# Gated token-fusion block with layer norms, convolution and an int8 product

A Trainium2 kernel in raw Bass, and a series of changes to it. Each change is traced through the code, then its result is given.

The kernel treats B images as `GROUPS` blocks of 256 tokens and, after token weighting, as `ITEMS` blocks of image and text rows, three per image. PE runs the matmuls and transposes into PSUM banks such as `h_ps`, `xt_ps`, `qt_ps`, `uvg_ps` and `acc_ps`; ACT and DVE evacuate, normalise and scale them; Pool computes powers, rounds, gates and issues the casting and accumulating loads. Each of these four walks `for place in range(PLACES)` and does the work that `GROUP_AT`, `ITEM_AT`, `TXT_AT` and `RHS_AT` set at that place, so the tables fix its program order. Semaphores, mostly one increment per group or item, order the engines against each other and guard the reuse of buffer slots and banks.

## The inputs

The reference program's inputs, by name, type and shape:

~~~text
x: float32 [4, 512, 256, 4]
txt: float32 [4, 77, 256]
L0_tok_weight: float32 [256, 4]
L0_tok_weighted_sum: float32 [256, 256]
L0_attn_gate_w1: float32 [256, 64]
L0_attn_gate_b1: float32 [64]
L0_attn_gate_w2: float32 [64, 32]
L0_attn_gate_b2: float32 [32]
L0_attn_U_w: float32 [256, 32]
L0_attn_V_w: float32 [256, 32]
L0_attn_conv_w: float32 [256, 3]
L0_attn_out_w: float32 [32, 256]
L0_attn_out_b: float32 [256]
L0_ffn_rhs: float32 [256, 256]
~~~

## The kernel

This version passes the check below. Parts that the changes do not touch are left out, as marked.

~~~python
from contextlib import ExitStack
import concourse.bass as bass
from concourse import mybir
P = 128
F32 = mybir.dt.float32
F32R = mybir.dt.float32r
BF16 = mybir.dt.bfloat16
I16 = mybir.dt.int16
ALU = mybir.AluOpType
ACT = mybir.ActivationFunctionType
AX_X = mybir.AxisListType.X
LN_EPS = 1e-5
INT8_MAX = 127.0
SCALE_FLOOR = 1e-12
ROUND = 12582912.0
LOW_ZERO = 16384.0
STEP = 16
GROUP_AT = dict(
    stats=(2, 7, 14, 25, 32, 43, 53, 60),
    rstd=(0, 4, 9, 16, 23, 32, 40, 47),
    norm=(4, 13, 23, 36, 45, 60, 71, 79),
    turn=(193, 322, 433, 593, 674, 817, 1009, 1017),
    move=(6, 16, 26, 38, 50, 62, 76, 82),
    hidden=(225, 369, 465, 625, 753, 849, 1012, 1021),
    relu=(11, 20, 34, 41, 57, 65, 81, 84),
    sums=(9, 16, 26, 34, 48, 52, 62, 67),
    gates=(-1, 371, -1, 641, -1, 881, -1, 1023),
    sigmoid=(-1, 21, -1, 44, -1, 67, -1, 86),
    gated=(-1, 10, -1, 24, -1, 39, -1, 54),
    high=(24, 25, 46, 48, 69, 70, 89, 90),
    low=(19, 20, 36, 38, 54, 57, 69, 72),
    mid=(8, 19, 27, 40, 58, 63, 78, 83),
    tap0=(10, 15, 23, 33, 45, 50),
    tap2=(11, 18, 27, 35, 49, 51),
    chip_high0=(-1, 1, 5),
    chip_high1=(-1, 2, 7),
    chip_low0=(-1, 1, 5),
    chip_low1=(-1, 3, 8),
    cast=(-1, -1, -1, 1, 3, 8, 15, 22),
    negate0=(-1, -1, -1, 10, 17, 29, 43, 59),
    add0=(-1, -1, -1, 5, 7, 14, 27, 33),
    negate1=(-1, -1, -1, 14, 22, 35, 49, 61),
    add1=(-1, -1, -1, 6, 11, 17, 28, 35),
)
ITEM_AT = dict(
    put=(-1, -1, 33, -1, -1, 56, -1, -1, 75, -1, -1, 93),
    conv=(449, 451, 561, 689, 690, 755, 929, 1015, 1019, 1024, 1028, 1031),
    mix=(450, 452, 577, 691, 694, 756, 930, 1016, 1020, 1025, 1029, 1034),
    stats=(21, 22, 29, 39, 40, 46, 56, 64, 65, 71, 76, 79),
    rstd=(12, 13, 26, 36, 37, 38, 46, 56, 58, 60, 67, 68),
    centre=(28, 31, 37, 51, 53, 64, 72, 85, 87, 94, 98, 101),
    keep=(30, 32, 39, 52, 54, 66, 74, 91, 92, 96, 100, 102),
    scale=(28, 30, 31, 41, 44, 58, 59, 68, 70, 74, 78, 81),
    round=(18, 21, 25, 31, 44, 45, 50, 55, 61, 62, 66, 70),
    lscale=(19, 20, 29, 42, 43, 48, 53, 57, 59, 65, 69, 71),
    turn=(626, 673, 693, 754, 1010, 1014, 1022, 1026, 1032, 1037, 1041, 1045),
    ints=(42, 47, 55, 73, 77, 80, 88, 95, 97, 99, 103, 104),
    product=(657, 692, 757, 1011, 1013, 1018, 1027, 1030, 1035, 1039, 1043, 1046),
    out=(37, 42, 47, 61, 63, 66, 73, 75, 77, 80, 82, 83),
    fin=(30, 34, 41, 49, 51, 52, 63, 64),
)
TXT_AT = dict(turn=289, hidden=321, gates=337, stats=4, uv=13, norm=9, move=12, relu=15,
              sigmoid=18, rstd=2)
RHS_AT = dict(turn=370, low=0, round=12, out=17, fold=24, fold_low=55, high=0, fold_high=68)
DIAG_AT = 3
WARM_AT = {1033: 1, 1036: 1, 1038: 1, 1040: 2, 1042: 2, 1044: 2, 1047: 5, 1048: 7, 1049: 2, 1050: 1, 1051:
           1, 1052: 1}
FIN_ON_DVE = 8
PLAIN = 1
BY_DMA = 3
RING = 3
X_SLOTS = 3
WARM_FIRST = 4
def early_fusion_kernel(nc, x0, x, ws, wt, txt, par, rhs, out, B, HI, T, D, ND, GH, R):
    CB = D // P
    KC = CB * ND
    L = HI + T
    PAIR = 2 * P
    HALVES = HI // PAIR
    GROUPS = B * HALVES
    ITEMS_PER_B = HALVES + 1
    ITEMS = B * ITEMS_PER_B
    TB = B * T
    assert HALVES == 2 and CB == 2 and KC == 8 and ND == 4 and GH + 2 * R == P
    C_WCAT = 0
    C_CONV = C_WCAT + CB * P
    C_OUTB = C_CONV + CB * 3
# ... lines 88 to 90 left out
    C_OUTW = C_W2 + P
    PAR = C_OUTW + D
    def item(j):
        b, i = divmod(j, ITEMS_PER_B)
        return b, i, (2 if i < HALVES else 1), (P if i < HALVES else T)
    LAST = ITEMS - ITEMS_PER_B
    TAPS_ON_PE = GROUPS - HALVES
    PLACES = max(max(places) for table in (GROUP_AT, ITEM_AT) for places in table.values()) + 1
    def groups(place, stage):
        return [g for g, at in enumerate(GROUP_AT[stage]) if at == place]
    def items(place, stage):
        return [j for j, at in enumerate(ITEM_AT[stage]) if at == place]
    RANGES = [(0, PAIR - 1), (PAIR - 1, L)]
    GLOB_RANGES = [(0, PAIR), (PAIR, L)]
    with ExitStack() as ctx:
        def sb(name, shape, dt=F32):
            return ctx.enter_context(nc.sbuf_tensor(name, shape, dt))
        def sem(name):
            return ctx.enter_context(nc.semaphore(name))
# ... lines 110 to 144 left out
        glob3 = sb("glob3", [3 * R, 2, L], F32R)
        outw3 = sb("outw3", [3 * R, D], F32R)
        stats2 = sb("stats2", [P, ITEMS, 2, 9])
        mv2 = sb("mv2", [P, ITEMS, 2, 2])
        rstd2 = sb("rstd2", [P, ITEMS, 2])
        amax = sb("amax", [P, ITEMS, 2])
        nstep = sb("nstep", [P, ITEMS, 2])
        lscale = sb("lscale", [P, ITEMS, 2])
        qmul = sb("qmul", [P, ITEMS, 2])
        xc = sb("xc", [P, 4, 2, D])
        v = sb("v", [P, 2, 2, D])
        qT = sb("qT", [P, 2, CB, PAIR], BF16)
        tmp = sb("tmp", [P, 2, 2, D])
        fin = sb("fin", [P, 4, 2, D])
        rmax = sb("rmax", [P, CB])
        rscale = sb("rscale", [P, CB])
        rinv = sb("rinv", [P, CB])
# ... lines 162 to 168 left out
        def bank(name):
            return ctx.enter_context(nc.psum_tensor(name, [P, 512], F32))
# ... lines 171 to 175 left out
        def h_of(g):
            return h_ps[g % 4][:, :].rearrange("p (t c) -> p t c", t=2)
        def h_item(j):
            b, i, _, _ = item(j)
            if i == HALVES and b == B - 2:
                return h_of(HALVES * b)
            if i == HALVES and b == B - 1:
                return h_of(HALVES * b - 1)
            return h_of(HALVES * b + min(i, HALVES - 1))
        def wait_fin(eng, j):
            if j < FIN_ON_DVE:
                eng.wait_ge(fin_pool, j + 1)
            else:
                eng.wait_ge(fin_dve, j - FIN_ON_DVE + 1)
        x_flat = x_sb[:, :, :, :].rearrange("p s k t -> p (s k t)")
        h2 = x_flat[:, X_SLOTS * KC * PAIR - 4 * 2 * D:].rearrange("p (n t d) -> p n t d", n=4, t=2)
        SRHS = X_SLOTS * KC * PAIR - 4 * 2 * D - CB * D
        srhs = x_flat[:, SRHS:SRHS + CB * D].rearrange("p (c d) -> p c d", c=CB)
        xt_v = xt_ps[:, :].rearrange("p (c t) -> p c t", c=CB)
        qt_v = qt_ps[:, :].rearrange("p (c t) -> p c t", c=CB)
        q16_v = qt_ps[:, 0:D].bitcast(BF16).rearrange("p (c t) -> p c t", c=CB)
        v_low = v[:, :, :, :].bitcast(BF16).rearrange("p n t (d h) -> p n t d h", h=2)
        acc_v = acc_ps[:, :].rearrange("p (t c) -> p t c", t=2)
        wcat = par_sb[:, C_WCAT:C_CONV].rearrange("p (c m) -> p c m", c=CB)
        conv_in = par_sb[:, C_CONV:C_OUTB].rearrange("p (c k) -> p c k", c=CB)
        conv = conv_minus
        outb = par_sb[:, C_OUTB:C_B1]
        b1 = par_sb[0:GH, C_B1:C_B1 + 1]
        b2 = par_sb[0:HALVES * R, C_B2:C_B2 + 1]
        w2 = par_sb[:, C_W2:C_OUTW]
        outw = par_sb[0:R, C_OUTW:PAR]
        HID, URO, VRO = slice(0, GH), slice(GH, GH + R), slice(GH + R, P)
        LOADS = [(0, 1, 2, 4, 6, KC), (0, KC // 2, KC)] + [(0, KC // 2, KC)] * (GROUPS - 2)
# ... lines 209 to 217 left out
        ident_zero = sem("ident_zero")
        ident_ready = sem("ident_ready")
        ident16_ready = sem("ident16_ready")
        ones_ready = sem("ones_ready")
        edges_ready = sem("edges_ready")
        txt_cleared = sem("txt_cleared")
        eps_ready = sem("eps_ready")
        minus_ready = sem("minus_ready")
        conv_minus_ready = sem("conv_minus_ready")
        w_tok_ready = sem("w_tok_ready")
        w_high_ready = sem("w_high_ready")
        w_low_ready = sem("w_low_ready")
        high_loaded = [[sem(f"high_loaded{r}_{n}") for n in range(2)] for r in range(RING)]
# ... lines 231 to 289 left out
        def load_x(eng, g, n):
            k = slice(LOADS[g][n], LOADS[g][n + 1])
            src = x[g - 1, :, k, :] if g else x0[k, :, :].rearrange("k p t -> p k t")
            eng.dma_start(x_sb[:, g % X_SLOTS, k, :], src).then_inc(x_loaded[g][n], 16)
        HALF_KC = [slice(0, KC // 2), slice(KC // 2, KC)]
        def turn_of(g):
            return 16 * ((g - BY_DMA) // RING + 1)
# ... lines 297 to 318 left out
        def _(pool):
            steps = [0]
            def then_wait(ins):
                steps[0] += 1
                ins.then_inc(pool_step, 1)
                pool.wait_ge(pool_step, steps[0])
# ... lines 325 to 329 left out
            def rsqrt(out_ap, var_ap, done):
                nc.gpsimd.tensor_tensor(out_ap, var_ap, exponent[0:out_ap.shape[0], 0:out_ap.shape[1]],
                                        ALU.pow).then_inc(done, 1)
            def coefficients(rows, first, n, done):
                rows, which = slice(0, rows), slice(first, first + n)
                nc.gpsimd.tensor_tensor(coef1[rows, which, :], mv1[rows, which, 0:3:2],
                                        rstd1[rows, which, :].broadcast_to([rows.stop, n, 2]),
                                        ALU.mult).then_inc(done, 1)
            def gated(g):
                b = g // HALVES
                if b >= 2:
                    pool.wait_ge(glob_high, 2 * HALVES * (b - 1))
                    pool.wait_ge(glob_low, HALVES * (b - 1))
                pool.wait_ge(gate_ready, b + 1)
                pool.wait_ge(us_ready, HALVES * (b + 1))
                nc.gpsimd.tensor_tensor(glob[:, b % 2, 0:PAIR], gate[:, b % 2, :], us[:, b % 2, :],
                                        ALU.mult).then_inc(glob_ready, 1)
                if b == 0:
                    pool.wait_ge(txt_gate, 1)
                    pool.wait_ge(txt_cleared, 1)
                pool.wait_ge(us_txt_ready, b + 1)
                nc.gpsimd.tensor_tensor(glob[:, b % 2, PAIR:PAIR + T], gate_txt[:, b * T:(b + 1) * T],
                                        us_txt[:, b % 2, :], ALU.mult).then_inc(glob_ready, 1)
            def load_high(g):
                if g == BY_DMA:
                    pool.wait_ge(x_loaded[BY_DMA - 1][-1], 16)
                if g >= PLAIN + RING:
                    pool.wait_ge(tok_done, g - RING + 1)
                for n, k in enumerate(HALF_KC):
                    nc.gpsimd.dma_start(x_high[:, g % RING, k, :], x[g - 1, :, k, :]).then_inc(high_loaded[g % RING][n],
                                                                                            16)
            def add_x(g, n):
                pool.wait_ge(negated[n], g - BY_DMA + 1)
                nc.gpsimd.dma_start(x_low[:, g % RING, HALF_KC[n], :], x[g - 1, :, HALF_KC[n], :],
                                    accum_op=ALU.add).then_inc(low_ready[g % RING][n], 16)
            for place in range(PLACES):
                for g in groups(place, "cast"):
# ... lines 367 to 371 left out
                if place == TXT_AT["rstd"]:
                    pool.wait_ge(txt_var, 1)
                    rsqrt(rstd1[0:T, 2 * GROUPS:2 * GROUPS + B, 0], mv1[0:T, 2 * GROUPS:2 * GROUPS + B, 1], txt_rstd)
                    pool.wait_ge(minus_ready, 1)
                    pool.wait_ge(txt_rstd, 1)
                    coefficients(T, 2 * GROUPS, B, txt_coef)
                for g in groups(place, "rstd"):
                    pool.wait_ge(var1_ready, g + 1)
                    rsqrt(rstd1[:, 2 * g:2 * g + 2, 0], mv1[:, 2 * g:2 * g + 2, 1], rstd1_ready)
                    if g == 0:
                        pool.wait_ge(minus_ready, 1)
                    pool.wait_ge(rstd1_ready, g + 1)
                    coefficients(P, 2 * g, 2, coef1_ready)
                for j in items(place, "rstd"):
                    _, _, nt, rows = item(j)
                    pool.wait_ge(var2_ready, j + 1)
                    rsqrt(rstd2[0:rows, j, 0:nt], mv2[0:rows, j, 0:nt, 1], rstd2_ready)
                for j in items(place, "lscale"):
                    _, _, nt, rows = item(j)
                    pool.wait_ge(qmul_ready, j + 1)
                    pool.wait_ge(rstd2_ready, j + 1)
                    nc.gpsimd.tensor_tensor(lscale[0:rows, j, 0:nt], nstep[0:rows, j, 0:nt], rstd2[0:rows, j, 0:nt],
                                            ALU.mult).then_inc(lscale_ready, 1)
                for j in items(place, "round"):
                    _, _, nt, rows = item(j)
                    pool.wait_ge(qmul_ready, j + 1)
                    if j >= 2:
                        pool.wait_ge(qt_done, j - 1)
                    for t in range(nt):
                        last = nc.gpsimd.tensor_scalar(v[0:rows, j % 2, t, :], xc[0:rows, j % 4, t, :],
                                                       qmul[0:rows, j, t:t + 1], ROUND + LOW_ZERO,
                                                       ALU.mult, ALU.add)
                    last.then_inc(v_ready, 1)
                for g in groups(place, "gated"):
                    gated(g)
                for j in items(place, "fin"):
                    if j < FIN_ON_DVE:
                        _, _, nt, rows = item(j)
                        pool.wait_ge(acc_read, j + 1)
                        pool.wait_ge(h2_ready, j + 1)
                        if j >= 4:
                            pool.wait_ge(out_stored[j % 4], 16 * (j // 4))
                        nc.gpsimd.tensor_tensor(fin[0:rows, j % 4, 0:nt, :], tmp[0:rows, j % 2, 0:nt, :],
                                                h2[0:rows, j % 4, 0:nt, :], ALU.add).then_inc(fin_pool, 1)
        @block.scalar
        def _(act):
            act.dma_start(wt_sb[:, :], wt).then_inc(wt_loaded, 16)
            for c in range(CB):
                act.dma_start(ws_sb[:, c, :], ws[:, c, :]).then_inc(ws_loaded[c], 16)
            act.wait_ge(x_loaded[0][-1], 16)
            act.wait_ge(ones_ready, 1)
            nc.scalar.activation(warm[:, :], ones[:, 0:1], ACT.Sigmoid).then_inc(warm_done, 1)
# ... lines 424 to 434 left out
            def split_high():
                for k in HALF_KC:
                    act.wait_ge(w_tok_ready, k.stop)
                    nc.scalar.activation(w_high[:, k, :], w_tok[:, k, :], ACT.Copy).then_inc(w_high_ready, 1)
            def chip_high(g, n):
                act.wait_ge(x_loaded[g][n], 16)
                if g - RING >= PLAIN:
                    act.wait_ge(tok_done, g - RING + 1)
                nc.scalar.activation(x_high[:, g % RING, HALF_KC[n], :], x_sb[:, g % X_SLOTS, HALF_KC[n], :],
                                     ACT.Copy).then_inc(chip_high_ready[n], 1)
            def rhs_fold_high():
                act.wait_ge(srhs_ready, 1)
                nc.scalar.activation(srhs_high[:, :, :], srhs[:, :, :], ACT.Copy).then_inc(srhs_rounded, 1)
            def negate(g, n):
                act.wait_ge(high_loaded[g % RING][n], turn_of(g))
                if g >= PLAIN + RING:
                    act.wait_ge(tok_done, g - RING + 1)
                nc.scalar.activation(x_low[:, g % RING, HALF_KC[n], :], x_high[:, g % RING, HALF_KC[n], :], ACT.Copy,
                                     scale=-1.0).then_inc(negated[n], 1)
            def txt_norm():
                act.wait_ge(txt_coef, 1)
                for b in range(B):
                    n = 2 * GROUPS + b
                    last = nc.scalar.activation(xn_txt[:, b, :], txt_sb[:, b, :], ACT.Identity,
                                                scale=coef1[0:T, n, 1:2], bias=coef1[0:T, n, 0:1])
                last.then_inc(txt_normed, 1)
            def txt_move():
                act.wait_ge(txt_turned, 1)
                for c, ps in enumerate((acc_ps, qt_ps)):
                    nc.scalar.activation(xnT[:, c, :, 1 + HI:1 + L],
                                         ps[:, 0:TB].rearrange("p (b t) -> p b t", b=B),
                                         ACT.Copy).then_inc(txt_xnT, 1)
            def txt_relu():
                act.wait_ge(txt_uvg, 1)
                act.wait_ge(par_loaded, 16)
                nc.scalar.activation(hid_txt[:, :], uvg_ps[HID, 0:TB], ACT.Relu, scale=-1.0, bias=b1).then_inc(txt_hid, 1)
            def outw_split():
                act.wait_ge(par_loaded, 16)
                for n in (0, 1):
                    nc.scalar.activation(outw3[n * R:(n + 1) * R, :], outw, ACT.Copy).then_inc(outw_high, 1)
            def txt_sigmoid():
                act.wait_ge(txt_gate_ps, 1)
                nc.scalar.activation(gate_txt[R:2 * R, :], uvg_ps[0:R, 0:TB], ACT.Sigmoid,
                                     bias=b2[0:R, :]).then_inc(txt_gate, 1)
            def put_txt(b):
                j = ITEMS_PER_B * b + HALVES
                act.wait_ge(h2_ready, j if b < B - 2 else j - 1 if b < B - 1 else LAST - 1)
                nc.scalar.activation(h_item(j)[0:T, 0, :], txt_sb[:, b, :], ACT.Copy).then_inc(txt_put, 1)
# ... lines 483 to 493 left out
            for place in range(PLACES):
# ... lines 495 to 506 left out
                for g in groups(place, "sigmoid"):
# ... lines 508 to 511 left out
                    nc.scalar.activation(gate[:, b % 2, :], xt_ps[0:HALVES * R, 0:PAIR], ACT.Sigmoid,
                                         bias=b2).then_inc(gate_ready, 1)
                for g in groups(place, "high"):
                    b, half = divmod(g, HALVES)
                    lo, hi = GLOB_RANGES[half]
                    act.wait_ge(glob_ready, 2 * b + half + 1)
                    if b >= 2:
                        act.wait_ge(mix_done, ITEMS_PER_B * (b - 1))
                    for n in (half, 2):
                        nc.scalar.activation(glob3[n * R:(n + 1) * R, b % 2, lo:hi],
                                             glob[half * R:(half + 1) * R, b % 2, 0:hi - lo],
                                             ACT.Copy).then_inc(glob_high, 1)
                for j in items(place, "ints"):
                    _, _, nt, rows = item(j)
                    act.wait_ge(qt_done, j + 1)
                    if j >= 2:
                        act.wait_ge(acc_done, j - 1)
                    dst = qT if j < FIN_ON_DVE else qT_wide
                    nc.scalar.activation(dst[:, j % 2, :, 0:nt * rows], q16_v[:, :, 0:nt * rows].bitcast(I16),
                                         ACT.Copy, bias=-LOW_ZERO).then_inc(qT_ready, 1)
                for g in groups(place, "norm"):
                    act.wait_ge(coef1_ready, g + 1)
                    if g >= 2:
                        act.wait_ge(xt_done, g - 1)
                    for t in range(2):
                        last = nc.scalar.activation(xn[:, g % 2, t, :], h_of(g)[:, t, :], ACT.Identity,
                                                    scale=coef1[:, 2 * g + t, 1:2], bias=coef1[:, 2 * g + t, 0:1])
                    last.then_inc(xn_ready, 1)
                for j in items(place, "centre"):
                    _, _, nt, rows = item(j)
                    act.wait_ge(var2_ready, j + 1)
                    if j >= 4:
                        act.wait_ge(v_ready, j - 3)
                    for t in range(nt):
                        last = nc.scalar.activation(xc[0:rows, j % 4, t, :], h_item(j)[0:rows, t, :],
                                                    ACT.Identity, scale=-1.0, bias=mv2[0:rows, j, t, 0:1])
                    last.then_inc(xc_ready, 1)
                for j in items(place, "keep"):
                    _, _, nt, rows = item(j)
                    act.wait_ge(var2_ready, j + 1)
                    if j >= 4:
                        wait_fin(act, j - 4)
                    nc.scalar.activation(h2[0:rows, j % 4, 0:nt, :], h_item(j)[0:rows, 0:nt, :],
                                         ACT.Copy).then_inc(h2_ready, 1)
                if place == TXT_AT["norm"]:
                    txt_norm()
# ... lines 558 to 583 left out
        def _(dve):
            steps = [0]
            def then_wait(ins):
                steps[0] += 1
                ins.then_inc(dve_step, 1)
                dve.wait_ge(dve_step, steps[0])
            nc.vector.memset(ones[:, :], 1.0).then_inc(ones_ready, 1)
            nc.vector.memset(xnT[:, :, :, 0:1], 0.0)
            nc.vector.memset(xnT[:, :, :, L + 1:L + 2], 0.0).then_inc(edges_ready, 1)
            nc.vector.memset(us_txt[0:R, :, :], 0.0)
            nc.vector.memset(gate_txt[0:R, :], 0.0).then_inc(txt_cleared, 1)
            nc.vector.memset(mv1[:, :, 2:3], -1.0).then_inc(minus_ready, 1)
            nc.vector.memset(stats1[:, :, 6:8], 0.0)
            nc.vector.memset(stats2[:, :, :, 6:8], 0.0)
            nc.vector.memset(stats1[:, :, 8:9], D * LN_EPS)
            nc.vector.memset(stats2[:, :, :, 8:9], D * LN_EPS).then_inc(eps_ready, 1)
            dve.wait_ge(eps_ready, 1)
            for kc in range(KC):
                c, d = divmod(kc, ND)
                if d == 0:
                    dve.wait_ge(ws_loaded[c], 16)
                if c == 0:
                    dve.wait_ge(wt_spread, d + 1)
                nc.vector.tensor_tensor(w_tok[:, kc, :], ws_sb[:, c, :], wt_ps[d], ALU.mult).then_inc(w_tok_ready, 1)
            def statistics(stats, mv, src, nt, rows, done):
                for t in range(nt):
                    last = nc.vector.bn_stats(stats[0:rows, t, 0:6], src(t))
                then_wait(last)
                for t in range(nt):
                    last = nc.vector.bn_aggr(mv[0:rows, t, 0:2], stats[0:rows, t, :])
                last.then_inc(done, 1)
            TX = 2 * GROUPS
            def txt_stats():
                dve.wait_ge(txt_loaded, 16)
                statistics(stats1[:, TX:TX + B, :], mv1[:, TX:TX + B, :], lambda b: txt_sb[:, b, :], B, T, txt_var)
            def split_low():
                for n, k in enumerate(HALF_KC):
                    dve.wait_ge(w_high_ready, n + 1)
                    nc.vector.tensor_tensor(w_low[:, k, :], w_tok[:, k, :], w_high[:, k, :].bitcast(F32),
                                            ALU.subtract).then_inc(w_low_ready, 1)
            def chip_low(g, n):
                dve.wait_ge(chip_high_ready[n], g - PLAIN + 1)
                nc.vector.tensor_tensor(x_low[:, g % RING, HALF_KC[n], :], x_sb[:, g % X_SLOTS, HALF_KC[n], :],
                                        x_high[:, g % RING, HALF_KC[n], :].bitcast(F32),
                                        ALU.subtract).then_inc(chip_low_ready[n], 1)
            def rhs_round():
                dve.wait_ge(rhs_loaded, 16)
                then_wait(nc.vector.tensor_reduce(rmax[:, :], rhs_sb[:, :, :], AX_X, ALU.max,
                                                  apply_absolute_value=True))
                then_wait(nc.vector.tensor_scalar(rscale[:, :], rmax[:, :], SCALE_FLOOR, 1.0 / INT8_MAX,
                                                  ALU.max, ALU.mult))
                then_wait(nc.vector.reciprocal(rinv[:, :], rscale[:, :]))
                for c in range(CB):
                    last = nc.vector.tensor_scalar(vr[:, c, :], rhs_sb[:, c, :], rinv[:, c:c + 1], ROUND, ALU.mult,
                                                   ALU.add)
                last.then_inc(rhs_rounded, 1)
            def outw_low():
                dve.wait_ge(outw_high, 2)
                nc.vector.tensor_tensor(outw3[2 * R:3 * R, :], outw, outw3[0:R, :].bitcast(F32), ALU.subtract)
            def txt_uv_out():
                dve.wait_ge(txt_uvg, 1)
                nc.vector.tensor_copy(u_txt[VRO, :], uvg_ps[URO, 0:TB])
                for b in range(B):
                    at = slice(b * T, (b + 1) * T)
                    last = nc.vector.tensor_tensor_scan(sum_txt[VRO, at], ones[VRO, 0:T], uvg_ps[VRO, at], 0.0,
                                                        ALU.mult, ALU.add)
                last.then_inc(txt_uv, 1)
            def rhs_out():
                dve.wait_ge(rhs_turned, 1)
                nc.vector.tensor_scalar(qrhs[:, :, :], qt_v, -ROUND, None, ALU.add)
                nc.vector.tensor_scalar(rs_row[:, :], acc_ps[:, 0:D], -1.0, None,
                                        ALU.mult).then_inc(rhs_ready, 1)
            def rhs_fold():
                dve.wait_ge(rhs_ready, 1)
                for c in range(CB):
                    last = nc.vector.tensor_tensor(srhs[:, c, :], qrhs[:, c, :], rs_row[:, :], ALU.mult)
                last.then_inc(srhs_ready, 1)
            def rhs_fold_low():
                dve.wait_ge(srhs_rounded, 1)
                nc.vector.tensor_tensor(srhs_low[:, :, :], srhs[:, :, :], srhs_high[:, :, :].bitcast(F32),
                                        ALU.subtract).then_inc(srhs_split, 1)
            def scan(b, start, n, vsrc):
                first = csum[VRO, b % 2, start - 1:start] if start else 0.0
                then_wait(nc.vector.tensor_tensor_scan(csum[VRO, b % 2, start:start + n], ones[VRO, 0:n], vsrc,
                                                       first, ALU.mult, ALU.add))
            def conv_tap(g, tap):
                b, half = divmod(g, HALVES)
                lo, hi = RANGES[half]
                for c in range(CB):
                    if tap == 0:
                        dve.wait_ge(conv_start, CB * g + c + 1)
                    else:
                        dve.wait_ge(conv_tap0, CB * g + c + 1)
# ... lines 677 to 680 left out
            for place in range(PLACES):
                for g in groups(place, "stats"):
                    dve.wait_ge(tok_done, g + 1)
                    statistics(stats1[:, 2 * g:2 * g + 2, :], mv1[:, 2 * g:2 * g + 2, :],
                               lambda t: h_of(g)[:, t, :], 2, P, var1_ready)
                for j in items(place, "stats"):
                    _, _, nt, rows = item(j)
                    dve.wait_ge(mix_done, j + 1)
                    statistics(stats2[:, j, :, :], mv2[:, j, :, :], lambda t: h_item(j)[0:rows, t, :], nt, rows,
                               var2_ready)
                for g in groups(place, "low"):
                    b, half = divmod(g, HALVES)
                    lo, hi = GLOB_RANGES[half]
                    if g == 0:
                        outw_low()
                    dve.wait_ge(glob_high, 2 * g + 1)
                    own, other = slice(half * R, (half + 1) * R), slice((1 - half) * R, (2 - half) * R)
                    nc.vector.tensor_tensor(glob3[other, b % 2, lo:hi], glob[own, b % 2, 0:hi - lo],
                                            glob3[own, b % 2, lo:hi].bitcast(F32), ALU.subtract).then_inc(glob_low, 1)
                for j in items(place, "scale"):
                    _, _, nt, rows = item(j)
                    a, am, qm = (z[0:rows, j, 0:nt] for z in (amax, nstep, qmul))
                    dve.wait_ge(xc_ready, j + 1)
                    then_wait(nc.vector.tensor_reduce(a, xc[0:rows, j % 4, 0:nt, :], AX_X, ALU.max,
                                                      apply_absolute_value=True))
                    then_wait(nc.vector.tensor_scalar(am, a, SCALE_FLOOR * LN_EPS ** 0.5, -1.0 / INT8_MAX,
                                                      ALU.max, ALU.mult))
                    nc.vector.reciprocal(qm, am).then_inc(qmul_ready, 1)
                for g in groups(place, "sums"):
                    b, half = divmod(g, HALVES)
                    dve.wait_ge(uvg_done, g + 1)
                    scan(b, half * PAIR, PAIR, uvg_ps[VRO, 0:PAIR])
                    if b >= 2:
                        dve.wait_ge(glob_ready, 2 * (b - 2) + half + 1)
                    nc.vector.tensor_tensor(us[half * R:(half + 1) * R, b % 2, :], uvg_ps[URO, 0:PAIR],
                                            csum[VRO, b % 2, half * PAIR:(half + 1) * PAIR],
                                            ALU.mult).then_inc(us_ready, 1)
                    if half == HALVES - 1:
                        nc.vector.scalar_tensor_tensor(out=us_txt[R:2 * R, b % 2, :], in0=sum_txt[VRO, b * T:(b + 1) * T],
                                                       scalar=csum[VRO, b % 2, HI - 1:HI],
                                                       in1=u_txt[VRO, b * T:(b + 1) * T], op0=ALU.add,
                                                       op1=ALU.mult).then_inc(us_txt_ready, 1)
                for j in items(place, "out"):
                    _, _, nt, rows = item(j)
                    dve.wait_ge(lscale_ready, j + 1)
                    dve.wait_ge(acc_done, j + 1)
                    if j >= FIN_ON_DVE:
                        dve.wait_ge(h2_ready, j + 1)
                        dve.wait_ge(out_stored[j % 4], 16 * (j // 4))
                        for t in range(nt):
                            last = nc.vector.scalar_tensor_tensor(out=fin[0:rows, j % 4, t, :],
                                                                  in0=acc_v[0:rows, t, :],
                                                                  scalar=lscale[0:rows, j, t:t + 1],
                                                                  in1=h2[0:rows, j % 4, t, :], op0=ALU.mult,
                                                                  op1=ALU.add)
                        last.then_inc(fin_dve, 1)
                        continue
                    if j >= 2:
                        wait_fin(dve, j - 2)
                    for t in range(nt):
                        last = nc.vector.scalar_tensor_tensor(out=tmp[0:rows, j % 2, t, :],
                                                              in0=acc_v[0:rows, t, :],
                                                              scalar=lscale[0:rows, j, t:t + 1],
                                                              in1=rs_row[0:rows, :], op0=ALU.mult, op1=ALU.mult)
                    last.then_inc(acc_read, 1)
                for g in groups(place, "tap0"):
                    if g < TAPS_ON_PE:
                        conv_tap(g, 0)
# ... lines 749 to 770 left out
        def _(pe):
            def tok(g, kc):
                if g < PLAIN and kc in LOADS[g]:
                    pe.wait_ge(x_loaded[g][LOADS[g].index(kc)], 16)
                if g == 0:
                    pe.wait_ge(w_tok_ready, kc + 1)
                if g >= 4 and kc == 0:
                    b, half = divmod(g - 4, HALVES)
                    pe.wait_ge(h2_ready, ITEMS_PER_B * b + (half + 1 if half < HALVES - 1 else half + 2))
                if g < PLAIN:
                    for t in range(2):
                        last = nc.tensor.matmul(h_of(g)[:, t, :], x_sb[:, g % X_SLOTS, kc, t * P:(t + 1) * P], w_tok[:, kc, :],
                                                start=(kc == 0 and t == 0), stop=(kc == KC - 1),
                                                skip_group_check=True)
                else:
                    half_kc = kc // (KC // 2)
                    if kc % (KC // 2) == 0 and g < BY_DMA:
                        pe.wait_ge(chip_high_ready[half_kc], g - PLAIN + 1)
                        pe.wait_ge(chip_low_ready[half_kc], g - PLAIN + 1)
                    elif kc % (KC // 2) == 0:
                        pe.wait_ge(high_loaded[g % RING][half_kc], turn_of(g))
                        pe.wait_ge(low_ready[g % RING][half_kc], turn_of(g))
                    if g == PLAIN and kc == 0:
                        pe.wait_ge(w_high_ready, 2)
                        pe.wait_ge(w_low_ready, 2)
                    for t in range(2):
                        at = slice(t * P, (t + 1) * P)
                        nc.tensor.matmul(h_of(g)[:, t, :], x_high[:, g % RING, kc, at], w_high[:, kc, :],
                                         start=(kc == 0 and t == 0), stop=False, skip_group_check=True)
                        nc.tensor.matmul(h_of(g)[:, t, :], x_high[:, g % RING, kc, at], w_low[:, kc, :],
                                         start=False, stop=False, skip_group_check=True)
                        last = nc.tensor.matmul(h_of(g)[:, t, :], x_low[:, g % RING, kc, at], w_high[:, kc, :],
                                                start=False, stop=(kc == KC - 1), skip_group_check=True)
                if kc == KC - 1:
                    last.then_inc(tok_done, 1)
            def txt_turn():
                pe.wait_ge(ident_ready, 1)
                pe.wait_ge(txt_normed, 1)
                for c, ps in enumerate((acc_ps, qt_ps)):
                    for b in range(B):
                        last = nc.tensor.transpose(ps[:, b * T:(b + 1) * T], xn_txt[:, b, c * P:(c + 1) * P],
                                                   ident[0:T, 0:T])
                last.then_inc(txt_turned, 1)
            def txt_hidden():
                pe.wait_ge(txt_xnT, 2)
                pe.wait_ge(us_ready, 1)
                pe.wait_ge(hid_ready, 1)
                for c in range(CB):
                    last = nc.tensor.matmul(uvg_ps[:, 0:TB].rearrange("p (b t) -> p b t", b=B), wcat[:, c, :],
                                            xnT[:, c, :, 1 + HI:1 + L], start=(c == 0), stop=(c == CB - 1))
                last.then_inc(txt_uvg, 1)
            def txt_gates():
                pe.wait_ge(txt_hid, 1)
                nc.tensor.matmul(uvg_ps[0:R, 0:TB], w2[0:GH, 0:R], hid_txt[:, :], start=True, stop=True).then_inc(txt_gate_ps, 1)
# ... lines 825 to 861 left out
            def gates(g):
                b = g // HALVES
                pe.wait_ge(hid_ready, HALVES * (b + 1))
                nc.tensor.matmul(xt_ps[:, 0:PAIR], w2, hid[:, b % 2, :], start=True,
                                 stop=True).then_inc(gate_done, 1)
            def local(j):
# ... lines 868 to 876 left out
                for t in range(nt):
                    at = i * PAIR + t * P
                    for c in range(CB):
# ... lines 880 to 882 left out
                        if taps_here:
                            for n, tap in enumerate((0, 2)):
                                nc.tensor.matmul(part, xnT[:, c, b, at + tap:at + tap + rows], tap_diag[:, c, n, :],
                                                 start=False, stop=False, skip_group_check=True)
            def mix(j):
                b, i, nt, rows = item(j)
                pe.wait_ge(glob_high, 2 * (HALVES * b + min(i + 1, HALVES)))
# ... lines 890 to 895 left out
            def q_turn(j):
                _, _, nt, rows = item(j)
                pe.wait_ge(v_ready, j + 1)
                if j == 0:
                    pe.wait_ge(rhs_ready, 1)
                    pe.wait_ge(ident16_ready, 1)
                else:
                    pe.wait_ge(qT_ready, j)
                for c in range(CB):
                    for t in range(nt):
                        last = nc.tensor.transpose(q16_v[:, c, t * P:t * P + rows],
                                                   v_low[0:rows, j % 2, t, c * P:(c + 1) * P, 0],
                                                   ident16[0:rows, 0:rows])
                last.then_inc(qt_done, 1)
            def ffn(j):
                _, _, nt, rows = item(j)
                pe.wait_ge(qT_ready, j + 1)
                if j > FIN_ON_DVE:
                    pe.wait_ge(fin_dve, j - FIN_ON_DVE)
                elif j >= 1:
                    pe.wait_ge(acc_read, j)
                for t in range(nt):
                    at = slice(t * P, t * P + rows)
                    for c in range(CB):
                        if j < FIN_ON_DVE:
                            last = nc.tensor.matmul(acc_v[0:rows, t, :], qT[:, j % 2, c, at], qrhs[:, c, :],
                                                    start=(t == 0 and c == 0), stop=(c == CB - 1), skip_group_check=True)
                        else:
                            pe.wait_ge(srhs_split, 1)
                            for n, part in enumerate((srhs_high, srhs_low)):
                                last = nc.tensor.matmul(acc_v[0:rows, t, :], qT_wide[:, j % 2, c, at], part[:, c, :],
                                                        start=(t == 0 and c == 0 and n == 0),
                                                        stop=(c == CB - 1 and n == 1), skip_group_check=True)
                last.then_inc(acc_done, 1)
            def keep_warm(out_ap, n):
                for _ in range(n):
                    nc.tensor.matmul(out_ap, ones[:, 0:P], ones[:, 0:P], start=True, stop=True)
# ... lines 933 to 941 left out
                last.then_inc(wt_spread, 1)
            for place in range(PLACES):
                step, after = divmod(place, STEP)
                if after == 0 and step < KC * GROUPS:
                    tok(*divmod(step, KC))
                if place in WARM_AT:
                    pe.wait_ge(xnT_ready, GROUPS)
                    keep_warm(xt_ps[:, 0:P], WARM_AT[place])
                if place == TXT_AT["turn"]:
                    txt_turn()
                if place == TXT_AT["hidden"]:
                    txt_hidden()
                if place == TXT_AT["gates"]:
                    txt_gates()
# ... lines 956 to 971 left out
def kernel(x, txt, L0_tok_weight, L0_tok_weighted_sum, L0_attn_gate_w1, L0_attn_gate_b1, L0_attn_gate_w2,
# ... lines 973 to 978 left out
    B, HI, I, ND = x.shape
    T, D = txt.shape[1:]
    GH, R = L0_attn_gate_w2.shape
    G, CB = B * HI // 256, I // P
    xl = f(x.reshape(G, 256, CB, P, ND).transpose(0, 3, 2, 4, 1).reshape(G, P, CB * ND, 256))
    def by_block(a):
        return f(a.reshape(a.shape[0] // P, P, -1).transpose(1, 0, 2))
# ... lines 986 to 991 left out
    for a in (f(L0_attn_gate_b1)[:, None], np.tile(f(L0_attn_gate_b2), 2)[:, None], gate_w2, f(L0_attn_out_w)):
# ... lines 993 to 1005 left out
    args = [nc.dram_tensor(f"{n}_dram", a.shape, mybir.dt.from_np(a.dtype), kind="ExternalInput").ap()
            for n, a in arrays.items()]
    out = nc.dram_tensor("out_dram", (B, HI + T, D), F32, kind="ExternalOutput").ap()
# ... lines 1009 to 1012 left out
~~~

## The check

Each version is built for the chip and then run in the instruction-level simulator with its race detector on. The run must end, and the outputs must be finite and agree with the reference within bounds. A version can fail by a data race (a PSUM bank conflict among them), a semaphore race, a deadlock, NaN or inf, wrong values, a read of memory that it has not written, or a refusal by the build. The simulator fills memory that was never written with NaN and refuses most reads of bytes that still belong to an earlier tile.

## Change 1, to the kernel above

This one passes the check and is taken as given; a later change starts from it.

~~~diff
--- before.py
+++ after.py
@@ -148,11 +148,10 @@
         mv2 = sb("mv2", [P, ITEMS, 2, 2])
         rstd2 = sb("rstd2", [P, ITEMS, 2])
         amax = sb("amax", [P, ITEMS, 2])
-        nstep = sb("nstep", [P, ITEMS, 2])
         lscale = sb("lscale", [P, ITEMS, 2])
         qmul = sb("qmul", [P, ITEMS, 2])
-        xc = sb("xc", [P, 4, 2, D])
-        v = sb("v", [P, 2, 2, D])
+        xc = sb("xc", [P, 4, 2, D + 1])
+        v = sb("v", [P, 2, 2, D], I16)
         qT = sb("qT", [P, 2, CB, PAIR], BF16)
         tmp = sb("tmp", [P, 2, 2, D])
         fin = sb("fin", [P, 4, 2, D])
@@ -194,7 +193,7 @@
         xt_v = xt_ps[:, :].rearrange("p (c t) -> p c t", c=CB)
         qt_v = qt_ps[:, :].rearrange("p (c t) -> p c t", c=CB)
         q16_v = qt_ps[:, 0:D].bitcast(BF16).rearrange("p (c t) -> p c t", c=CB)
-        v_low = v[:, :, :, :].bitcast(BF16).rearrange("p n t (d h) -> p n t d h", h=2)
+        v16 = v[:, :, :, :].bitcast(BF16)
         acc_v = acc_ps[:, :].rearrange("p (t c) -> p t c", t=2)
         wcat = par_sb[:, C_WCAT:C_CONV].rearrange("p (c m) -> p c m", c=CB)
         conv_in = par_sb[:, C_CONV:C_OUTB].rearrange("p (c k) -> p c k", c=CB)
@@ -221,6 +220,7 @@
         ones_ready = sem("ones_ready")
         edges_ready = sem("edges_ready")
         txt_cleared = sem("txt_cleared")
+        floor_ready = sem("floor_ready")
         eps_ready = sem("eps_ready")
         minus_ready = sem("minus_ready")
         conv_minus_ready = sem("conv_minus_ready")
@@ -390,7 +390,7 @@
                     _, _, nt, rows = item(j)
                     pool.wait_ge(qmul_ready, j + 1)
                     pool.wait_ge(rstd2_ready, j + 1)
-                    nc.gpsimd.tensor_tensor(lscale[0:rows, j, 0:nt], nstep[0:rows, j, 0:nt], rstd2[0:rows, j, 0:nt],
+                    nc.gpsimd.tensor_tensor(lscale[0:rows, j, 0:nt], amax[0:rows, j, 0:nt], rstd2[0:rows, j, 0:nt],
                                             ALU.mult).then_inc(lscale_ready, 1)
                 for j in items(place, "round"):
                     _, _, nt, rows = item(j)
@@ -398,9 +398,8 @@
                     if j >= 2:
                         pool.wait_ge(qt_done, j - 1)
                     for t in range(nt):
-                        last = nc.gpsimd.tensor_scalar(v[0:rows, j % 2, t, :], xc[0:rows, j % 4, t, :],
-                                                       qmul[0:rows, j, t:t + 1], ROUND + LOW_ZERO,
-                                                       ALU.mult, ALU.add)
+                        last = nc.gpsimd.tensor_scalar(v[0:rows, j % 2, t, :], xc[0:rows, j % 4, t, 0:D],
+                                                       qmul[0:rows, j, t:t + 1], INT8_MAX, ALU.mult, ALU.mult)
                     last.then_inc(v_ready, 1)
                 for g in groups(place, "gated"):
                     gated(g)
@@ -528,7 +527,7 @@
                         act.wait_ge(acc_done, j - 1)
                     dst = qT if j < FIN_ON_DVE else qT_wide
                     nc.scalar.activation(dst[:, j % 2, :, 0:nt * rows], q16_v[:, :, 0:nt * rows].bitcast(I16),
-                                         ACT.Copy, bias=-LOW_ZERO).then_inc(qT_ready, 1)
+                                         ACT.Copy).then_inc(qT_ready, 1)
                 for g in groups(place, "norm"):
                     act.wait_ge(coef1_ready, g + 1)
                     if g >= 2:
@@ -543,7 +542,7 @@
                     if j >= 4:
                         act.wait_ge(v_ready, j - 3)
                     for t in range(nt):
-                        last = nc.scalar.activation(xc[0:rows, j % 4, t, :], h_item(j)[0:rows, t, :],
+                        last = nc.scalar.activation(xc[0:rows, j % 4, t, 0:D], h_item(j)[0:rows, t, :],
                                                     ACT.Identity, scale=-1.0, bias=mv2[0:rows, j, t, 0:1])
                     last.then_inc(xc_ready, 1)
                 for j in items(place, "keep"):
@@ -592,6 +591,7 @@
             nc.vector.memset(xnT[:, :, :, L + 1:L + 2], 0.0).then_inc(edges_ready, 1)
             nc.vector.memset(us_txt[0:R, :, :], 0.0)
             nc.vector.memset(gate_txt[0:R, :], 0.0).then_inc(txt_cleared, 1)
+            nc.vector.memset(xc[:, :, :, D:D + 1], SCALE_FLOOR * LN_EPS ** 0.5).then_inc(floor_ready, 1)
             nc.vector.memset(mv1[:, :, 2:3], -1.0).then_inc(minus_ready, 1)
             nc.vector.memset(stats1[:, :, 6:8], 0.0)
             nc.vector.memset(stats2[:, :, :, 6:8], 0.0)
@@ -651,7 +651,7 @@
             def rhs_out():
                 dve.wait_ge(rhs_turned, 1)
                 nc.vector.tensor_scalar(qrhs[:, :, :], qt_v, -ROUND, None, ALU.add)
-                nc.vector.tensor_scalar(rs_row[:, :], acc_ps[:, 0:D], -1.0, None,
+                nc.vector.tensor_scalar(rs_row[:, :], acc_ps[:, 0:D], -1.0 / INT8_MAX, None,
                                         ALU.mult).then_inc(rhs_ready, 1)
             def rhs_fold():
                 dve.wait_ge(rhs_ready, 1)
@@ -699,13 +699,13 @@
                                             glob3[own, b % 2, lo:hi].bitcast(F32), ALU.subtract).then_inc(glob_low, 1)
                 for j in items(place, "scale"):
                     _, _, nt, rows = item(j)
-                    a, am, qm = (z[0:rows, j, 0:nt] for z in (amax, nstep, qmul))
+                    a, qm = (z[0:rows, j, 0:nt] for z in (amax, qmul))
+                    if j == 0:
+                        dve.wait_ge(floor_ready, 1)
                     dve.wait_ge(xc_ready, j + 1)
                     then_wait(nc.vector.tensor_reduce(a, xc[0:rows, j % 4, 0:nt, :], AX_X, ALU.max,
                                                       apply_absolute_value=True))
-                    then_wait(nc.vector.tensor_scalar(am, a, SCALE_FLOOR * LN_EPS ** 0.5, -1.0 / INT8_MAX,
-                                                      ALU.max, ALU.mult))
-                    nc.vector.reciprocal(qm, am).then_inc(qmul_ready, 1)
+                    nc.vector.reciprocal(qm, a).then_inc(qmul_ready, 1)
                 for g in groups(place, "sums"):
                     b, half = divmod(g, HALVES)
                     dve.wait_ge(uvg_done, g + 1)
@@ -904,7 +904,7 @@
                 for c in range(CB):
                     for t in range(nt):
                         last = nc.tensor.transpose(q16_v[:, c, t * P:t * P + rows],
-                                                   v_low[0:rows, j % 2, t, c * P:(c + 1) * P, 0],
+                                                   v16[0:rows, j % 2, t, c * P:(c + 1) * P],
                                                    ident16[0:rows, 0:rows])
                 last.then_inc(qt_done, 1)
             def ffn(j):
~~~

## Change 2, on top of change 1

~~~diff
--- before.py
+++ after.py
@@ -66,6 +66,8 @@
 WARM_AT = {1033: 1, 1036: 1, 1038: 1, 1040: 2, 1042: 2, 1044: 2, 1047: 5, 1048: 7, 1049: 2, 1050: 1, 1051:
            1, 1052: 1}
 FIN_ON_DVE = 8
+TURN_TWO = 6
+ACC_TWO = 7
 PLAIN = 1
 BY_DMA = 3
 RING = 3
@@ -181,6 +183,8 @@
             if i == HALVES and b == B - 1:
                 return h_of(HALVES * b - 1)
             return h_of(HALVES * b + min(i, HALVES - 1))
+        def acc_of(j):
+            return acc_v[(j - ACC_TWO + 1) % 2 if j >= ACC_TWO else 0]
         def wait_fin(eng, j):
             if j < FIN_ON_DVE:
                 eng.wait_ge(fin_pool, j + 1)
@@ -194,7 +198,7 @@
         qt_v = qt_ps[:, :].rearrange("p (c t) -> p c t", c=CB)
         q16_v = qt_ps[:, 0:D].bitcast(BF16).rearrange("p (c t) -> p c t", c=CB)
         v16 = v[:, :, :, :].bitcast(BF16)
-        acc_v = acc_ps[:, :].rearrange("p (t c) -> p t c", t=2)
+        acc_v = [ps[:, :].rearrange("p (t c) -> p t c", t=2) for ps in (acc_ps, uvg_ps)]
         wcat = par_sb[:, C_WCAT:C_CONV].rearrange("p (c m) -> p c m", c=CB)
         conv_in = par_sb[:, C_CONV:C_OUTB].rearrange("p (c k) -> p c k", c=CB)
         conv = conv_minus
@@ -352,7 +356,7 @@
                                         us_txt[:, b % 2, :], ALU.mult).then_inc(glob_ready, 1)
             def load_high(g):
                 if g == BY_DMA:
-                    pool.wait_ge(x_loaded[BY_DMA - 1][-1], 16)
+                    pool.wait_ge(x_loaded[BY_DMA - 1][0], 16)
                 if g >= PLAIN + RING:
                     pool.wait_ge(tok_done, g - RING + 1)
                 for n, k in enumerate(HALF_KC):
@@ -729,7 +733,7 @@
                         dve.wait_ge(out_stored[j % 4], 16 * (j // 4))
                         for t in range(nt):
                             last = nc.vector.scalar_tensor_tensor(out=fin[0:rows, j % 4, t, :],
-                                                                  in0=acc_v[0:rows, t, :],
+                                                                  in0=acc_of(j)[0:rows, t, :],
                                                                   scalar=lscale[0:rows, j, t:t + 1],
                                                                   in1=h2[0:rows, j % 4, t, :], op0=ALU.mult,
                                                                   op1=ALU.add)
@@ -739,7 +743,7 @@
                         wait_fin(dve, j - 2)
                     for t in range(nt):
                         last = nc.vector.scalar_tensor_tensor(out=tmp[0:rows, j % 2, t, :],
-                                                              in0=acc_v[0:rows, t, :],
+                                                              in0=acc_of(j)[0:rows, t, :],
                                                               scalar=lscale[0:rows, j, t:t + 1],
                                                               in1=rs_row[0:rows, :], op0=ALU.mult, op1=ALU.mult)
                     last.then_inc(acc_read, 1)
@@ -910,20 +914,25 @@
             def ffn(j):
                 _, _, nt, rows = item(j)
                 pe.wait_ge(qT_ready, j + 1)
-                if j > FIN_ON_DVE:
-                    pe.wait_ge(fin_dve, j - FIN_ON_DVE)
+                if j == ACC_TWO:
+                    pe.wait_ge(us_ready, GROUPS)
+                    pe.wait_ge(hid_ready, GROUPS)
                 elif j >= 1:
-                    pe.wait_ge(acc_read, j)
+                    read = j - 1 if j > ACC_TWO else j
+                    if read > FIN_ON_DVE:
+                        pe.wait_ge(fin_dve, read - FIN_ON_DVE)
+                    else:
+                        pe.wait_ge(acc_read, read)
                 for t in range(nt):
                     at = slice(t * P, t * P + rows)
                     for c in range(CB):
                         if j < FIN_ON_DVE:
-                            last = nc.tensor.matmul(acc_v[0:rows, t, :], qT[:, j % 2, c, at], qrhs[:, c, :],
+                            last = nc.tensor.matmul(acc_of(j)[0:rows, t, :], qT[:, j % 2, c, at], qrhs[:, c, :],
                                                     start=(t == 0 and c == 0), stop=(c == CB - 1), skip_group_check=True)
                         else:
                             pe.wait_ge(srhs_split, 1)
                             for n, part in enumerate((srhs_high, srhs_low)):
-                                last = nc.tensor.matmul(acc_v[0:rows, t, :], qT_wide[:, j % 2, c, at], part[:, c, :],
+                                last = nc.tensor.matmul(acc_of(j)[0:rows, t, :], qT_wide[:, j % 2, c, at], part[:, c, :],
                                                         start=(t == 0 and c == 0 and n == 0),
                                                         stop=(c == CB - 1 and n == 1), skip_group_check=True)
                 last.then_inc(acc_done, 1)
~~~

From item `ACC_TWO` on the change alternates the products of `ffn` between `acc_ps` and `uvg_ps`, and `load_high` waits for an earlier part of `x_loaded`. Two things are to be checked: whether the waits of `ffn(ACC_TWO)` on `us_ready` and `hid_ready` cover all earlier use of `uvg_ps` and can be met there, and whether later waits on `acc_read` and `fin_dve` cover the bank's previous reader.

In `sums`, DVE's last read of `uvg_ps` is the `tensor_tensor` carrying `.then_inc(us_ready, 1)`, one per group. `gates` awaits `hid_ready, HALVES * (b + 1)`, so 8 ends both counts; `txt_hidden` awaits the same pair before it overwrites the bank. The last `hidden` is at PE place 1021 and `ffn(7)` at 1030. Between them, `gates(7)` at 1023 has awaited `hid_ready` 8. Pool's `gated(7)` at 54 awaits `us_ready` 8 before `round` of item 7 at 55, whose `v_ready` is awaited by `q_turn(7)` at 1026. Both counts stand before `ffn(7)` asks for them. The text reads of `uvg_ps`, at ACT places 15 and 18 and DVE place 13, come earlier in those engines' order than group 7's `relu` at 84 and `sums` at 67.

`acc_of` gives `uvg_ps` for items 7, 9 and 11, `acc_ps` for 8 and 10. `out` adds to `acc_read` for items 0 to 7, then to `fin_dve`. `ffn(8)` awaits `acc_read` 7, item 6's read; `ffn(9)` awaits 8, item 7's; `ffn(10)` and `ffn(11)` await `fin_dve` 1 and 2, the reads of items 8 and 9. Each is the overwritten bank's last reader.

In `load_high`, group 3 takes slot 0 of `x_high`, which groups 0 to 2 never use: group 0 is below `PLAIN` and is read from `x_sb`.

Verdict: it passes the check.

Result: the version passed the check.

## Change 3, to the kernel above

~~~diff
--- before.py
+++ after.py
@@ -66,6 +66,7 @@
 WARM_AT = {1033: 1, 1036: 1, 1038: 1, 1040: 2, 1042: 2, 1044: 2, 1047: 5, 1048: 7, 1049: 2, 1050: 1, 1051:
            1, 1052: 1}
 FIN_ON_DVE = 8
+ACC_TWO = 7
 PLAIN = 1
 BY_DMA = 3
 RING = 3
@@ -182,6 +183,8 @@
             if i == HALVES and b == B - 1:
                 return h_of(HALVES * b - 1)
             return h_of(HALVES * b + min(i, HALVES - 1))
+        def acc_of(j):
+            return acc_v[(j - ACC_TWO + 1) % 2 if j >= ACC_TWO else 0]
         def wait_fin(eng, j):
             if j < FIN_ON_DVE:
                 eng.wait_ge(fin_pool, j + 1)
@@ -195,7 +198,7 @@
         qt_v = qt_ps[:, :].rearrange("p (c t) -> p c t", c=CB)
         q16_v = qt_ps[:, 0:D].bitcast(BF16).rearrange("p (c t) -> p c t", c=CB)
         v_low = v[:, :, :, :].bitcast(BF16).rearrange("p n t (d h) -> p n t d h", h=2)
-        acc_v = acc_ps[:, :].rearrange("p (t c) -> p t c", t=2)
+        acc_v = [ps[:, :].rearrange("p (t c) -> p t c", t=2) for ps in (acc_ps, uvg_ps)]
         wcat = par_sb[:, C_WCAT:C_CONV].rearrange("p (c m) -> p c m", c=CB)
         conv_in = par_sb[:, C_CONV:C_OUTB].rearrange("p (c k) -> p c k", c=CB)
         conv = conv_minus
@@ -729,7 +732,7 @@
                         dve.wait_ge(out_stored[j % 4], 16 * (j // 4))
                         for t in range(nt):
                             last = nc.vector.scalar_tensor_tensor(out=fin[0:rows, j % 4, t, :],
-                                                                  in0=acc_v[0:rows, t, :],
+                                                                  in0=acc_of(j)[0:rows, t, :],
                                                                   scalar=lscale[0:rows, j, t:t + 1],
                                                                   in1=h2[0:rows, j % 4, t, :], op0=ALU.mult,
                                                                   op1=ALU.add)
@@ -739,7 +742,7 @@
                         wait_fin(dve, j - 2)
                     for t in range(nt):
                         last = nc.vector.scalar_tensor_tensor(out=tmp[0:rows, j % 2, t, :],
-                                                              in0=acc_v[0:rows, t, :],
+                                                              in0=acc_of(j)[0:rows, t, :],
                                                               scalar=lscale[0:rows, j, t:t + 1],
                                                               in1=rs_row[0:rows, :], op0=ALU.mult, op1=ALU.mult)
                     last.then_inc(acc_read, 1)
@@ -910,20 +913,25 @@
             def ffn(j):
                 _, _, nt, rows = item(j)
                 pe.wait_ge(qT_ready, j + 1)
-                if j > FIN_ON_DVE:
-                    pe.wait_ge(fin_dve, j - FIN_ON_DVE)
+                if j == ACC_TWO:
+                    pe.wait_ge(us_ready, GROUPS)
+                    pe.wait_ge(hid_ready, GROUPS)
                 elif j >= 1:
-                    pe.wait_ge(acc_read, j)
+                    read = j - 1 if j > ACC_TWO else j
+                    if read > FIN_ON_DVE:
+                        pe.wait_ge(fin_dve, read - FIN_ON_DVE)
+                    else:
+                        pe.wait_ge(acc_read, read)
                 for t in range(nt):
                     at = slice(t * P, t * P + rows)
                     for c in range(CB):
                         if j < FIN_ON_DVE:
-                            last = nc.tensor.matmul(acc_v[0:rows, t, :], qT[:, j % 2, c, at], qrhs[:, c, :],
+                            last = nc.tensor.matmul(acc_of(j)[0:rows, t, :], qT[:, j % 2, c, at], qrhs[:, c, :],
                                                     start=(t == 0 and c == 0), stop=(c == CB - 1), skip_group_check=True)
                         else:
                             pe.wait_ge(srhs_split, 1)
                             for n, part in enumerate((srhs_high, srhs_low)):
-                                last = nc.tensor.matmul(acc_v[0:rows, t, :], qT_wide[:, j % 2, c, at], part[:, c, :],
+                                last = nc.tensor.matmul(acc_of(j)[0:rows, t, :], qT_wide[:, j % 2, c, at], part[:, c, :],
                                                         start=(t == 0 and c == 0 and n == 0),
                                                         stop=(c == CB - 1 and n == 1), skip_group_check=True)
                 last.then_inc(acc_done, 1)
~~~

The change makes `ffn` alternate its products between `acc_ps` and `uvg_ps` from item `ACC_TWO` on, with waits to match. Two things are to be checked: whether later waits on `acc_read` and `fin_dve` name the last read of the bank that `acc_of(j)` returns, and whether the `us_ready` and `hid_ready` counts awaited by `ffn(ACC_TWO)` are reachable at its place and cover every read of `uvg_ps`.

`acc_of(j)` returns `acc_ps` up to item 6, then `uvg_ps` for 7, 9 and 11 and `acc_ps` for 8 and 10. `out` adds one to `acc_read` for each of items 0 to 7 and one to `fin_dve` from item 8. With `read = j - 1`, `ffn(8)` needs `acc_read` 7, which item 6 completes on `acc_ps`; `ffn(9)` needs 8, item 7 on `uvg_ps`; `ffn(10)` needs `fin_dve` 1, item 8; `ffn(11)` needs 2, item 9. Every count names the last read of the bank returned, and comes from an item whose product PE issued two calls earlier.

`sums` ends DVE's reads of each group in `uvg_ps` with the instruction that increments `us_ready`, and `gates` awaits `hid_ready` at two per image, so both end at `GROUPS`, 8. `ffn(7)` stands at PE place 1030. PE awaited `hid_ready` 8 in `gates(7)` at 1023. Pool awaited `us_ready` 8 in `gated(7)` at 54, ahead of `round` of item 7 at 55, and `q_turn(7)` at 1026 follows that `v_ready`. Both waits find their counts complete, with the last `hidden` already issued at 1021. The text reads of `uvg_ps`, at ACT places 15 and 18 and DVE place 13, come earlier in those engines' order than group 7's `relu` at 84 and `sums` at 67.

Verdict: it passes the check.

Result: the version passed the check.

## Change 4, on top of change 2

~~~diff
--- before.py
+++ after.py
@@ -13,7 +13,6 @@
 INT8_MAX = 127.0
 SCALE_FLOOR = 1e-12
 ROUND = 12582912.0
-LOW_ZERO = 16384.0
 STEP = 16
 GROUP_AT = dict(
     stats=(2, 7, 14, 25, 32, 43, 53, 60),
@@ -183,6 +182,8 @@
             if i == HALVES and b == B - 1:
                 return h_of(HALVES * b - 1)
             return h_of(HALVES * b + min(i, HALVES - 1))
+        def q16_of(j):
+            return q16_v[(j - TURN_TWO + 1) % 2 if j >= TURN_TWO else 0]
         def acc_of(j):
             return acc_v[(j - ACC_TWO + 1) % 2 if j >= ACC_TWO else 0]
         def wait_fin(eng, j):
@@ -196,7 +197,7 @@
         srhs = x_flat[:, SRHS:SRHS + CB * D].rearrange("p (c d) -> p c d", c=CB)
         xt_v = xt_ps[:, :].rearrange("p (c t) -> p c t", c=CB)
         qt_v = qt_ps[:, :].rearrange("p (c t) -> p c t", c=CB)
-        q16_v = qt_ps[:, 0:D].bitcast(BF16).rearrange("p (c t) -> p c t", c=CB)
+        q16_v = [ps[:, 0:D].bitcast(BF16).rearrange("p (c t) -> p c t", c=CB) for ps in (qt_ps, xt_ps)]
         v16 = v[:, :, :, :].bitcast(BF16)
         acc_v = [ps[:, :].rearrange("p (t c) -> p t c", t=2) for ps in (acc_ps, uvg_ps)]
         wcat = par_sb[:, C_WCAT:C_CONV].rearrange("p (c m) -> p c m", c=CB)
@@ -356,7 +357,7 @@
                                         us_txt[:, b % 2, :], ALU.mult).then_inc(glob_ready, 1)
             def load_high(g):
                 if g == BY_DMA:
-                    pool.wait_ge(x_loaded[BY_DMA - 1][0], 16)
+                    pool.wait_ge(x_loaded[BY_DMA - 1][-1], 16)
                 if g >= PLAIN + RING:
                     pool.wait_ge(tok_done, g - RING + 1)
                 for n, k in enumerate(HALF_KC):
@@ -530,7 +531,7 @@
                     if j >= 2:
                         act.wait_ge(acc_done, j - 1)
                     dst = qT if j < FIN_ON_DVE else qT_wide
-                    nc.scalar.activation(dst[:, j % 2, :, 0:nt * rows], q16_v[:, :, 0:nt * rows].bitcast(I16),
+                    nc.scalar.activation(dst[:, j % 2, :, 0:nt * rows], q16_of(j)[:, :, 0:nt * rows].bitcast(I16),
                                          ACT.Copy).then_inc(qT_ready, 1)
                 for g in groups(place, "norm"):
                     act.wait_ge(coef1_ready, g + 1)
@@ -903,11 +904,13 @@
                 if j == 0:
                     pe.wait_ge(rhs_ready, 1)
                     pe.wait_ge(ident16_ready, 1)
+                elif j == TURN_TWO:
+                    pe.wait_ge(gate_ready, B)
                 else:
-                    pe.wait_ge(qT_ready, j)
+                    pe.wait_ge(qT_ready, j - 1 if j > TURN_TWO else j)
                 for c in range(CB):
                     for t in range(nt):
-                        last = nc.tensor.transpose(q16_v[:, c, t * P:t * P + rows],
+                        last = nc.tensor.transpose(q16_of(j)[:, c, t * P:t * P + rows],
                                                    v16[0:rows, j % 2, t, c * P:(c + 1) * P],
                                                    ident16[0:rows, 0:rows])
                 last.then_inc(qt_done, 1)
@@ -954,8 +957,8 @@
                 if after == 0 and step < KC * GROUPS:
                     tok(*divmod(step, KC))
                 if place in WARM_AT:
-                    pe.wait_ge(xnT_ready, GROUPS)
-                    keep_warm(xt_ps[:, 0:P], WARM_AT[place])
+                    pe.wait_ge(h2_ready, ITEMS - ITEMS_PER_B)
+                    keep_warm(h_ps[0][:, 0:P], WARM_AT[place])
                 if place == TXT_AT["turn"]:
                     txt_turn()
                 if place == TXT_AT["hidden"]:
~~~

The change alternates the `q_turn` transposes between `qt_ps` and `xt_ps` from item `TURN_TWO` on, moves the `keep_warm` output to `h_ps[0]`, and restores the last-part wait in `load_high`. Two things are to be checked: whether `h_ps[0]` holds nothing still needed once `h2_ready` admits `keep_warm`, and whether PE issues every `gates` call behind `gate_ready` reaching `B` before `q_turn(TURN_TWO)`.

`h_item` places items 6 and 8 in `h_ps[0]`; items 9, 10 and 11 use `h_ps[2]`, `h_ps[3]` and `h_ps[1]`. `ITEMS - ITEMS_PER_B` is 9, and `keep` adds one to `h2_ready` per item in order, so `keep_warm` passes only after `keep` of item 8, at ACT place 92 behind its `centre` at 87. The `stats` reads precede both through `var2_ready`. Nothing needed is left in that bank.

`q16_of(6)` selects `xt_ps`, and `q_turn(6)` stands at PE place 1022, where it meets `pe.wait_ge(gate_ready, B)` with `B` = 4. The `gates` calls stand at 371, 641, 881 and 1023. Each raises `gate_done` by one, and the `sigmoid` over its product in `xt_ps` raises `gate_ready` by one. At 1022 only three calls have been issued, so `gate_ready` stops at 3.

PE waits for the fourth `sigmoid`, at ACT place 86. That `sigmoid` needs the product of `gates(7)`. `gates(7)` is behind PE's wait, at 1023. Pool's `gated(7)` stops on the same missing fourth count, and the run cannot end.

Verdict: it deadlocks.

Result: the version deadlocked.

~~~text
DeadlockException: Deadlock detected!
simulate(): machine quiescent with 25 timeline(s) still parked — deadlock:
  core 0 I-1734: parked on DeviceAcquire { device: Engine { engine: PE, component: WAIT_STAGE }, role: OTHER, parts: DeviceParts { mask: 65535, mode: 0 } }
  core 0 I-1734: parked on SemWait { wait: SyncWait { sync_type: semaphore, id: 184, ant_name: Some("gate_ready"), wait_mode: sem_ge_imm, wait_value: Some(4), wait_reg: None }, receive_overhead_ns: 29 }
  core 0 I-1735: parked on DeviceAcquire { device: Engine { engine: PE, component: WAIT_STAGE }, role: OTHER, parts: DeviceParts { mask: 65535, mode: 0 } }
  core 0 I-1736: parked on DeviceAcquire { device: Engine { engine: PE, component: WAIT_STAGE }, role: OTHER, parts: DeviceParts { mask: 65535, mode: 0 } }
[cut]
~~~
